# A change to a kernel

A Trainium2 kernel in Tile for eight cores. Each change is traced through the code before it is run; then its result is given, and at the end why.

## The inputs

From the reference program:

~~~python
kernel_name = 'mk_adj_ffn_d1_adj_r2_20ecc3'
~~~

The reference program's inputs, by name, type and shape, before any split over the cores:

~~~text
x: bfloat16 [128, 128, 128]
adj: bfloat16 [128, 128, 128]
L0_gnn_e_weight: bfloat16 [128, 128]
L0_gnn_Wx: bfloat16 [128, 128]
L0_gnn_Wh: bfloat16 [128, 128]
L0_gnn_b: bfloat16 [128]
L0_ffn_gate_w: bfloat16 [128, 16]
L0_ffn_gate_b: bfloat16 [16]
L0_ffn_w1: bfloat16 [16, 128, 256]
L0_ffn_b1: bfloat16 [16, 256]
L0_ffn_w2: bfloat16 [16, 256, 128]
L0_ffn_b2: bfloat16 [16, 128]
L0_ffn_gamma: bfloat16 [128]
L0_ffn_beta: bfloat16 [128]
~~~

## The kernel

This version passes the check below.

~~~python
import contextlib
from concourse import mybir, masks
import concourse.bass as bass
BF = mybir.dt.bfloat16
F32 = mybir.dt.float32
ALU = mybir.AluOpType
ACTF = mybir.ActivationFunctionType
ENG = mybir.EngineType
NB = 16
L = 128
D = 128
NE = 16
S = 8
NCH = L // S
SP_ = 32
NA = 10
NXP = 5
NSEM = 16
def input_shard_spec():
    cores = ("core_a", "core_b", "hbm")
    return {"x": (cores, None, None), "adj": (cores, None, None)}
def kernel(tc, ins, outs):
    nc = tc.nc
    x, adj = ins["x"], ins["adj"]
    out = outs[0]
    st = contextlib.ExitStack()
    with st:
        st.enter_context(tc.manual_schedule())
        cst = st.enter_context(tc.tile_pool(name="cst", bufs=1))
        wk = st.enter_context(tc.tile_pool(name="wk", bufs=3))
        big = st.enter_context(tc.tile_pool(name="big", bufs=3))
        hp = st.enter_context(tc.tile_pool(name="hp", bufs=5))
        dr = st.enter_context(tc.tile_pool(name="dr", bufs=3, space=bass.MemoryType.DRAM))
        ppx = st.enter_context(tc.tile_pool(name="ppx", bufs=2, space=bass.MemoryType.PSUM))
        ppz = st.enter_context(tc.tile_pool(name="ppz", bufs=3, space=bass.MemoryType.PSUM))
        ppo = st.enter_context(tc.tile_pool(name="ppo", bufs=1, space=bass.MemoryType.PSUM))
        ppt = st.enter_context(tc.tile_pool(name="ppt", bufs=2, space=bass.MemoryType.PSUM))
        x_l = cst.tile([128, NB, D], BF, name="x_l")
        g_l = cst.tile([128, NB, L], BF, name="g_l")
        ew = cst.tile([128, 128], BF, name="ew")
        wx = cst.tile([128, 128], BF, name="wx")
        wh = cst.tile([128, 128], BF, name="wh")
        bvec = cst.tile([128, 1], BF, name="bvec")
        gw = cst.tile([128, NE], BF, name="gw")
        b2 = cst.tile([128, D], BF, name="b2")
        gam = cst.tile([128, D], BF, name="gam")
        bet = cst.tile([128, D], BF, name="bet")
        gbt = cst.tile([128, NE], BF, name="gbt")
        w1 = cst.tile([128, NE, 256], BF, name="w1")
        w1a = cst.tile([128, NE, 256], BF, name="w1a")
        x_t = cst.tile([128, NCH, D], BF, name="x_t")
        w2 = cst.tile([128, NE, 2, D], BF, name="w2")
        def ld_x(c):
            def f():
                nc.sync.dma_start(out=x_t[:, c, :], in_=x[:, c * S:(c + 1) * S, :].rearrange("b t d -> b (t d)"))
            return f
        for q in range(4):
            bs = slice(q * 4, q * 4 + 4)
            nc.sync.dma_start(out=x_l[:, bs, :], in_=x[bs].rearrange("b l d -> l b d"))
            nc.sync.dma_start(out=g_l[:, bs, :], in_=adj[bs].rearrange("b l d -> l b d"))
        nc.scalar.dma_start(out=ew[:], in_=ins["L0_gnn_e_weight"][:, :])
        nc.scalar.dma_start(out=wx[:], in_=ins["L0_gnn_Wx"][:, :])
        warm = cst.tile([128, 1], F32, name="warm")
        nc.vector.memset(warm[:], 0.0)
        nc.scalar.activation(warm[:], warm[:], ACTF.Tanh)
        nc.sync.dma_start(out=bvec[:], in_=ins["L0_gnn_b"][:].rearrange("(p o) -> p o", o=1))
        nc.sync.dma_start(out=wh[:], in_=ins["L0_gnn_Wh"][:, :])
        nc.sync.dma_start(out=gw[:], in_=ins["L0_ffn_gate_w"][:, :])
        for c in range(4):
            ld_x(c)()
        nc.sync.dma_start(out=w1[:], in_=ins["L0_ffn_w1"].rearrange("e h f -> h e f"))
        nc.sync.dma_start(out=w1a[127:128, :, :], in_=ins["L0_ffn_b1"].rearrange("(o e) f -> o e f", o=1))
        nc.sync.dma_start(out=gbt[:], in_=ins["L0_ffn_gate_b"][:].partition_broadcast(128))
        nc.sync.dma_start(out=bet[:], in_=ins["L0_ffn_beta"][:].partition_broadcast(128))
        nc.sync.dma_start(out=w2[:], in_=ins["L0_ffn_w2"].rearrange("e (a p) h -> p e a h", p=128))
        nc.vector.memset(b2[:], 0.0)
        nc.sync.dma_start(out=b2[0:NE, :], in_=ins["L0_ffn_b2"][:, :])
        nc.sync.dma_start(out=gam[:], in_=ins["L0_ffn_gamma"][:].partition_broadcast(128))
        idf = cst.tile([128, 128], F32, name="idf")
        masks.make_identity(nc, idf[:])
        half = cst.tile([128, 4], F32, name="half")
        nc.gpsimd.memset(half[:], 0.5)
        nhalf = cst.tile([128, 1], F32, name="nhalf")
        nc.gpsimd.memset(nhalf[:], -0.5)
        h0 = cst.tile([128, NB], BF, name="h0")
        nc.vector.memset(h0[:], 0.0)
        ones = cst.tile([128, 512], BF, name="ones")
        nc.vector.memset(ones[:], 1.0)
        Gp = [cst.tile([128, 128], BF, name=f"Gp{i}") for i in range(2)]
        xa = [cst.tile([128, 128], BF, name=f"xa{i}") for i in range(2)]
        for i in range(2):
            nc.vector.memset(Gp[i][:], 0.0)
            nc.vector.memset(xa[i][:], 1.0)
        cmat = cst.tile([128, 128], BF, name="cmat")
        nc.vector.tensor_scalar(cmat[:], idf[:], 1.0 / 128, None, ALU.subtract)
        idb = cst.tile([128, 128], BF, name="idb")
        nc.vector.tensor_copy(idb[:], idf[:])
        amat = cst.tile([128, 128], BF, name="amat")
        nc.gpsimd.affine_select(out=amat[:], in_=idb[:], compare_op=ALU.is_ge, fill=-1.0, base=126,
                                pattern=[[0, 128]], channel_multiplier=-1)
        rmat = cst.tile([128, 128], BF, name="rmat")
        nc.vector.tensor_copy(rmat[:], idb[:])
        nc.vector.memset(rmat[:, 127:128], -1.0)
        nc.gpsimd.affine_select(out=rmat[:], in_=rmat[:], compare_op=ALU.is_ge, fill=0.0, base=126,
                                pattern=[[0, 128]], channel_multiplier=-1)
        bdiag = cst.tile([128, 128], BF, name="bdiag")
        igh = cst.tile([128, 128 + NE], BF, name="igh")
        nc.vector.tensor_copy(igh[:, 0:128], idf[:])
        gl = cst.tile([128, NE], BF, name="gl")
        W = cst.tile([128, 128], BF, name="W")
        xT = cst.tile([128, NCH, 128], BF, name="xT")
        P_sb = cst.tile([128, L, NB], BF, name="P_sb")
        def rsq(o, v):
            nc.gpsimd.tensor_scalar(o, v, 1e-5, None, ALU.add)
            nc.gpsimd.tensor_tensor(o, o, nhalf[:], ALU.pow)
        pst = {}
        def fuse_w():
            p_e = ppt.tile([128, 128], F32, name="pt", tag="pt")
            nc.tensor.matmul(p_e[:], lhsT=ew[:], rhs=cmat[:], start=True, stop=True)
            ewT = cst.tile([128, 128], BF, name="ewT")
            nc.scalar.copy(ewT[:], p_e[:])
            p_w = ppt.tile([128, 128], F32, name="pt", tag="pt")
            nc.tensor.matmul(p_w[:], lhsT=ewT[:], rhs=wx[:], start=True, stop=True)
            nc.scalar.copy(W[:], p_w[:])
        def prep_stats(q):
            mv = wk.tile([128, 4, 2], F32, name="mv", bufs=4)
            sums = wk.tile([128, 4], F32, name="sums", bufs=4)
            rs = wk.tile([128, 4], F32, name="rs", bufs=4)
            pst[q] = mv, sums, rs
            stt = wk.tile([128, 4, 6], F32, name="stt", bufs=4)
            for j in range(4):
                nc.vector.bn_stats(stt[:, j, :], x_l[:, q * 4 + j, :])
            for j in range(4):
                nc.vector.bn_aggr(mv[:, j, :], stt[:, j, :])
            nc.gpsimd.tensor_scalar(rs[:], mv[:, :, 1], 1e-5, None, ALU.add)
            nc.gpsimd.tensor_tensor(rs[:], rs[:], half[:], ALU.pow)
            for j in range(4):
                junk = wk.tile([128, L], BF, name="junk")
                nc.scalar.activation(junk[:], g_l[:, q * 4 + j, :], ACTF.Copy, accum_out=sums[:, j:j + 1])
        def prep_agg(q):
            bs = slice(q * 4, q * 4 + 4)
            mv, sums, rs = pst[q]
            ri = wk.tile([128, 4], F32, name="ri", bufs=4)
            nc.vector.scalar_tensor_tensor(ri[:], sums[:], 1e-7, rs[:], ALU.max, ALU.mult)
            rr = wk.tile([128, 4], F32, name="rr", bufs=4)
            nc.vector.reciprocal(rr[:], ri[:])
            pz = ppz.tile([128, 4, 128], F32, name="pz", tag="pz")
            xs = wk.tile([128, 4, D], BF, name="xs", bufs=4)
            nc.vector.tensor_tensor(xs[:], x_l[:, bs, :], rr[:].unsqueeze(2).to_broadcast([128, 4, D]), ALU.mult)
            for j in range(4):
                nc.tensor.matmul(pz[:, j, :], lhsT=xs[:, j, :], rhs=g_l[:, q * 4 + j, :], start=True, stop=True)
            if q < 3:
                nc.scalar.copy(P_sb[:, :, bs], pz[:].rearrange("p b m -> p m b"))
            else:
                nc.scalar.copy(P_sb[:, 0:SP_, bs], pz[:, :, 0:SP_].rearrange("p b m -> p m b"))
                nc.vector.tensor_copy(P_sb[:, SP_:, bs], pz[:, :, SP_:].rearrange("p b m -> p m b"))
        yT = {}
        psx = {}
        def scan_bias(k):
            def f():
                p = ppx.tile([128, SP_, NB], F32, name="px", tag="px")
                psx[k] = p
                nc.tensor.matmul(p[:], lhsT=bdiag[:], rhs=ones[:], start=True, stop=False, skip_group_check=True)
            return f
        def scan_pre(k, lo=0, hi=SP_):
            def f():
                nc.tensor.matmul(psx[k][:, lo:hi, :], lhsT=W[:], rhs=P_sb[:, k * SP_ + lo:k * SP_ + hi, :],
                                 start=False, stop=False, skip_group_check=True)
            return f
        prep_stats(0)
        prep_stats(1)
        fuse_w()
        prep_agg(0)
        prep_stats(2)
        prep_agg(1)
        prep_stats(3)
        nc.vector.tensor_scalar(bdiag[:], idf[:], bvec[:, 0:1], None, ALU.mult)
        scan_bias(0)()
        prep_agg(2)
        prep_agg(3)
        units = []
        def add(key, fn):
            units.append((key, len(units), fn))
        def aug_gate():
            p = ppt.tile([128, NE], F32, name="pt", tag="pt")
            nc.tensor.matmul(p[:], lhsT=cmat[:], rhs=gw[:], start=True, stop=True)
            nc.vector.tensor_copy(igh[:, 128:], p[:])
            nc.vector.tensor_tensor(gl[:], p[:], igh[:, 128:], ALU.subtract)
        def aug_w1(e):
            def f():
                p = ppz.tile([128, 256], F32, name="pz", tag="pz")
                nc.tensor.matmul(p[:], lhsT=amat[:], rhs=w1[:, e, :], start=True, stop=True)
                nc.vector.tensor_copy(w1a[0:127, e, :], p[0:127, :])
            return f
        def tr_x(c):
            def f():
                p = ppt.tile([128, 128], BF, name="pt", tag="pt")
                nc.tensor.transpose(p[:], x_t[:, c, :], idb[:])
                nc.vector.tensor_copy(xT[:, c, :], p[:])
            return f
        def scan_step(t):
            def f():
                c, tl = divmod(t, S)
                if tl == 0:
                    yT[c] = big.tile([128, NB, S], BF, name="yT", bufs=5)
                if t == 0:
                    hprev = h0[:]
                else:
                    pc, ptl = divmod(t - 1, S)
                    hprev = yT[pc][:, :, ptl]
                ps = psx[t // SP_][:, t % SP_, :]
                nc.tensor.matmul(ps, lhsT=wh[:], rhs=hprev, start=False, stop=True, skip_group_check=True)
            return f
        def scan_act(t):
            def f():
                c, tl = divmod(t, S)
                nc.scalar.activation(yT[c][:, :, tl], psx[t // SP_][:, t % SP_, :], ACTF.Tanh)
            return f
        ev = [dr.tile([8, 128, D], BF, name=f"ev{c}", bufs=1) for c in range(NCH)]
        osb = [cst.tile([128, D], BF, name=f"osb{c}") for c in range(NCH)]
        env = {c: {} for c in range(NCH)}
        po_all = ppo.tile([128, 2, D], F32, name="po")
        cc = st.enter_context(tc.collective(replica_groups=[list(range(8))],
                                            shared_outs=[e[:] for e in ev], sems=NSEM))
        def stage_a(c, ab):
            e_ = env[c]
            def a0():
                p = ppt.tile([128, 128 + NE], F32, name="pt", tag="pt")
                yf = yT[c][:].rearrange("p b t -> p (b t)")
                pg = p[:, 128:]
                nc.tensor.matmul(p[:], lhsT=yf, rhs=igh[:], start=True, stop=False, skip_group_check=True)
                nc.tensor.matmul(pg, lhsT=yf, rhs=gl[:], start=False, stop=False, skip_group_check=True)
                nc.tensor.matmul(pg, lhsT=xT[:, c, :], rhs=igh[:, 128:], start=False, stop=False, skip_group_check=True)
                nc.tensor.matmul(pg, lhsT=xT[:, c, :], rhs=gl[:], start=False, stop=True, skip_group_check=True)
                e_["p"] = p
            def a1():
                x1 = e_["x1"] = wk.tile([128, D], F32, name="x1", bufs=3)
                nc.vector.tensor_tensor(x1[:], e_["p"][:, 0:128], x_t[:, c, :], ALU.add)
            def a2():
                stt = e_["st"] = wk.tile([128, 6], F32, name="st1")
                nc.vector.bn_stats(stt[:], e_["x1"][:])
            def a3():
                mv = e_["mv"] = wk.tile([128, 2], F32, name="mv1")
                nc.vector.bn_aggr(mv[:], e_["st"][:])
            def a4():
                r = e_["r"] = wk.tile([128, 1], F32, name="r1")
                rsq(r[:], e_["mv"][:, 1:2])
            def a4b():
                e_["x1b"] = wk.tile([128, D], F32, name="x1b", bufs=6)
                nc.gpsimd.tensor_tensor(e_["x1b"][:], e_["x1"][:], bet[:], ALU.add)
            def a5():
                lg = e_["lg"] = wk.tile([128, NE], F32, name="lg")
                nc.vector.scalar_tensor_tensor(lg[:], e_["p"][:, 128:], e_["r"][:, 0:1], gbt[:], ALU.mult, ALU.add)
            def a6():
                mx = e_["mx"] = wk.tile([128, 8], F32, name="mx")
                nc.vector.max(mx[:], e_["lg"][:])
            def a7():
                nc.vector.tensor_scalar(xa[c % 2][:, 0:127], e_["x1"][:, 0:127], e_["mv"][:, 0:1], e_["r"][:, 0:1],
                                        ALU.subtract, ALU.mult)
            def a8():
                ctr = e_["ctr"] = wk.tile([128, 1], F32, name="ctr")
                mx = e_["mx"]
                nc.vector.tensor_scalar(ctr[:], mx[:, 0:1], mx[:, 1:2], -0.5, ALU.add, ALU.mult)
            def a9():
                msk = e_["msk"] = wk.tile([128, NE], F32, name="msk")
                nc.vector.tensor_scalar(msk[:], e_["lg"][:], e_["mx"][:, 1:2], 0.5, ALU.is_ge, ALU.mult)
            def a10():
                th = e_["th"] = wk.tile([128, NE], F32, name="th")
                nc.scalar.activation(th[:], e_["lg"][:], ACTF.Tanh, bias=e_["ctr"][:, 0:1])
            def a11():
                nc.vector.scalar_tensor_tensor(Gp[c % 2][:, 0:NE], e_["th"][:], 1.0, e_["msk"][:], ALU.add, ALU.mult)
            def a12():
                p2 = ppt.tile([128, 128], BF, name="pt", tag="pt")
                nc.tensor.transpose(p2[:], xa[c % 2][:], idb[:])
                e_["p2"] = p2
            def a13():
                e_["xaT"] = big.tile([128, 128], BF, name="xaT", bufs=5)
                nc.scalar.copy(e_["xaT"][:], e_["p2"][:])
            def a14():
                p = ppt.tile([128, 128], BF, name="pt", tag="pt")
                nc.tensor.transpose(p[:], Gp[c % 2][:], idb[:])
                e_["p3"] = p
            def a15():
                e_["GT"] = big.tile([128, 128], BF, name="GT", bufs=5)
                nc.scalar.copy(e_["GT"][:], e_["p3"][:])
            def a16():
                wbc = e_["wbc"] = big.tile([128, NE, 128], BF, name="wbc", bufs=3)
                scr = dr.tile([NE, 128], BF, name="scr")
                nc.sync.dma_start(out=scr[:], in_=e_["GT"][0:NE, :])
                nc.sync.dma_start(out=wbc[:].rearrange("p e t -> p (e t)"),
                                  in_=scr[:].rearrange("e t -> (e t)").partition_broadcast(128))
            loose = (0.05, 0.5, 0.9, 1.3, 1.5, 2.3, 3.4, 3.7, 3.75, 4.1, 4.15, 4.4, 4.9, 5.3, 5.5, 6.4, 6.8, 7.0)
            fast = ((0.05, a0), (0.4, a1), (0.65, a2), (0.95, a3), (1.15, a4), (1.9, a4b), (2.1, a5), (2.35, a6),
                         (2.4, a7), (2.7, a8), (2.75, a9), (2.95, a10), (2.9, a12), (3.2, a13), (3.4, a11),
                         (3.6, a14), (3.8, a15), (4.1, a16))
            for (d, f), dl in zip(fast, loose):
                add(ab + (d if c < 2 else dl), f)
        def XS(c, i):
            def f():
                if i == 0:
                    env[c]["xs"] = big.tile([128, NA, 128], BF, name="xse", bufs=3)
                n = NA - NXP
                en, a, b = ((nc.vector, 0, n), (nc.gpsimd, n, n + 2), (nc.gpsimd, n + 2, NA))[i]
                en.tensor_tensor(env[c]["xs"][:, a:b, :], env[c]["wbc"][:, a:b, :],
                                 env[c]["xaT"][:].unsqueeze(1).to_broadcast([128, b - a, 128]), ALU.mult)
            return f
        ga = []
        for i in range(0, NA, 2):
            ga.append(("A", [(i, 0), (i, 1), (i + 1, 0), (i + 1, 1)]))
        d0 = NA
        gd = [("D", [(d0 + k, 0) for k in range(4)]), ("D", [(d0 + k, 1) for k in range(4)]),
              ("D", [(d0 + 4, 0), (d0 + 5, 0), (d0 + 4, 1), (d0 + 5, 1)])]
        groups = [gd[0], ga[0], gd[1], ga[1], ga[2], gd[2], ga[3], ga[4]]
        def Z(c, g, k):
            def f():
                kind, blk = groups[g]
                e_ = env[c]
                if k == 0:
                    e_["pz", g] = ppz.tile([128, 4, 128], F32, name="pz", tag="pz")
                    e_["h", g] = hp.tile([128, 4, 128], BF, name="h")
                pz, h = e_["pz", g], e_["h", g]
                lo, hi = 2 * k, 2 * k + 2
                for j in range(lo, hi):
                    e, f_ = blk[j]
                    rhs = e_["xaT"][:] if kind == "D" else e_["xs"][:, e, :]
                    nc.tensor.matmul(pz[:, j, :], lhsT=w1a[:, e, f_ * 128:(f_ + 1) * 128], rhs=rhs,
                                     start=True, stop=True)
            return f
        def RELU(c, g, k):
            def f():
                kind, blk = groups[g]
                e_ = env[c]
                pz, h = e_["pz", g], e_["h", g]
                e0 = blk[0][0]
                if kind == "A":
                    nc.scalar.activation(h[:, 2 * k:2 * k + 2, :], pz[:, 2 * k:2 * k + 2, :], ACTF.Relu)
                elif blk[0][1] != blk[3][1]:
                    nc.vector.scalar_tensor_tensor(h[:, 2 * k:2 * k + 2, :], pz[:, 2 * k:2 * k + 2, :], 0.0,
                                                   e_["wbc"][:, e0:e0 + 2, :], ALU.max, ALU.mult)
                elif k == 0:
                    nc.vector.scalar_tensor_tensor(h[:], pz[:], 0.0, e_["wbc"][:, e0:e0 + 4, :], ALU.max, ALU.mult)
            return f
        def M2(c, g, k):
            def f():
                kind, blk = groups[g]
                e_ = env[c]
                po = po_all[:, c % 2, :]
                if g == 0 and k == 0:
                    nc.tensor.matmul(po, lhsT=e_["GT"][:], rhs=b2[:], start=True, stop=False, skip_group_check=True)
                    nc.tensor.matmul(po, lhsT=e_["xaT"][:], rhs=rmat[:], start=False, stop=False,
                                     skip_group_check=True)
                h = e_["h", g]
                for j in (2 * k, 2 * k + 1):
                    e, f_ = blk[j]
                    nc.tensor.matmul(po, lhsT=h[:, j, :], rhs=w2[:, e, f_, :],
                                     start=False, stop=(g == 7 and j == 3), skip_group_check=True)
            return f
        def stage_o(c, lb):
            e_ = env[c]
            def l0():
                y2 = e_["y2"] = wk.tile([128, D], F32, name="y2")
                nc.scalar.copy(y2[:], po_all[:, c % 2, :])
            def l1():
                stt = e_["st2"] = wk.tile([128, 6], F32, name="st2")
                nc.vector.bn_stats(stt[:], e_["y2"][:])
            def l2():
                mv = e_["mv2"] = wk.tile([128, 2], F32, name="mv2")
                nc.vector.bn_aggr(mv[:], e_["st2"][:])
            def l3():
                r = e_["r2"] = wk.tile([128, 1], F32, name="r2")
                rsq(r[:], e_["mv2"][:, 1:2])
            def l4():
                o1 = e_["o1"] = wk.tile([128, D], F32, name="o1")
                nc.vector.scalar_tensor_tensor(o1[:], e_["y2"][:], e_["mv2"][:, 0:1], gam[:],
                                               ALU.subtract, ALU.mult)
            def l5():
                nc.vector.scalar_tensor_tensor(osb[c][:], e_["o1"][:], e_["r2"][:, 0:1], e_["x1b"][:],
                                               ALU.mult, ALU.add)
            for d, f in ((0, l0), (0.3, l1), (0.7, l2), (0.9, l3), (1.3, l4), (2.6, l5), (3.0, SEND(c)),
                         (8.0, STORE(c))):
                add(lb + d, f)
        pend = {}
        def SEND(c):
            def f():
                k = c * NSEM // NCH
                pend[k] = pend.get(k, 0) + cc.remote_dma_broadcast_einops(
                    ev[c][:], osb[c][:], remote_sem=cc.sems[k], repeat="R p f -> S R p f")
                if c == NCH - 1 or (c + 1) * NSEM // NCH != k:
                    cc.wait_inc(cc.sems[k], pend[k], acquire=[ev[d][:] for d in range(NCH) if d * NSEM // NCH == k])
            return f
        def STORE(c):
            def f():
                nc.sync.dma_start(out=out[:, c * S:(c + 1) * S, :].rearrange("n t d -> n (t d)"),
                                  in_=ev[c][:].rearrange("r (b t) d -> (r b) (t d)", t=S))
            return f
        TF = 5.1
        T0 = 0.455
        f0 = S * T0 + 9.8
        n0 = int(f0 / T0)
        t1 = (f0 + (NCH - 1) * TF - 21 - n0 * T0) / (L - n0)
        def ts(n):
            return n * T0 if n <= n0 else n0 * T0 + (n - n0) * t1
        add(-0.5, scan_pre(0, 0, 8))
        add(-0.1, scan_pre(0, 8, SP_))
        add(-0.05, aug_gate)
        for c in range(4):
            add(0.1 + c * 0.3, tr_x(c))
        for c in range(4, NCH):
            add(ts(c * S) - 8, ld_x(c))
            add(ts(c * S), tr_x(c))
        for i in range(16):
            add((1.5 + i * 0.45), aug_w1((i + 10) % 16))
        for k in range(1, L // SP_):
            add(ts(k * SP_) - 6, scan_bias(k))
            add(ts(k * SP_) - 5, scan_pre(k))
        for t in range(L):
            add(ts(t), scan_step(t))
            add(ts(t) + 0.2, scan_act(t))
        for c in range(NCH):
            fb = f0 + c * TF
            ab = max(ts((c + 1) * S) + (0 if c < 2 else 0.3), fb - 16)
            stage_a(c, ab)
            for i in range(3):
                add(max(ab + (9.2 if c < 2 else 12.0), fb - 3) + 0.9 * max(0, i - 1), XS(c, i))
            G8 = TF / 8
            for g in range(8):
                for k in range(2):
                    add(fb + G8 * (g + 1.02 + 0.42 * k), RELU(c, g, k))
                    add(fb + G8 * (g + k / 2), Z(c, g, k))
                    add(fb + G8 * (3.1 + g * 0.9 + k * 0.45), M2(c, g, k))
            stage_o(c, fb + G8 * 9.9)
        units.sort(key=lambda u: (u[0], u[1]))
        for _, _, fn in units:
            fn()
~~~

## The check

Each version is built for the chip and then run in the instruction-level simulator with its race detector on. The run must end, and the outputs must be finite and agree with the reference within bounds. A version can fail by a data race, a semaphore race, a deadlock, NaN or inf, wrong values, a read of memory that it has not written, or a refusal by the build. The simulator fills memory that was never written with NaN and refuses most reads of bytes that still belong to an earlier tile. Tile gives a tile its slot at its first write; tiles of one tag take their slots in the order in which the code first writes them, while other ready work may be reordered; a deadlock over slots is found when the kernel is built.

## Change 1, to the kernel above

~~~diff
--- before.py
+++ after.py
@@ -33,8 +33,8 @@
         dr = st.enter_context(tc.tile_pool(name="dr", bufs=3, space=bass.MemoryType.DRAM))
         ppx = st.enter_context(tc.tile_pool(name="ppx", bufs=2, space=bass.MemoryType.PSUM))
         ppz = st.enter_context(tc.tile_pool(name="ppz", bufs=3, space=bass.MemoryType.PSUM))
-        ppo = st.enter_context(tc.tile_pool(name="ppo", bufs=1, space=bass.MemoryType.PSUM))
-        ppt = st.enter_context(tc.tile_pool(name="ppt", bufs=2, space=bass.MemoryType.PSUM))
+        ppo = st.enter_context(tc.tile_pool(name="ppo", bufs=2, space=bass.MemoryType.PSUM))
+        ppt = st.enter_context(tc.tile_pool(name="ppt", bufs=1, space=bass.MemoryType.PSUM))
         x_l = cst.tile([128, NB, D], BF, name="x_l")
         g_l = cst.tile([128, NB, L], BF, name="g_l")
         ew = cst.tile([128, 128], BF, name="ew")
@@ -66,12 +66,14 @@
         nc.sync.dma_start(out=bvec[:], in_=ins["L0_gnn_b"][:].rearrange("(p o) -> p o", o=1))
         nc.sync.dma_start(out=wh[:], in_=ins["L0_gnn_Wh"][:, :])
         nc.sync.dma_start(out=gw[:], in_=ins["L0_ffn_gate_w"][:, :])
-        for c in range(4):
+        for c in range(8):
             ld_x(c)()
         nc.sync.dma_start(out=w1[:], in_=ins["L0_ffn_w1"].rearrange("e h f -> h e f"))
         nc.sync.dma_start(out=w1a[127:128, :, :], in_=ins["L0_ffn_b1"].rearrange("(o e) f -> o e f", o=1))
         nc.sync.dma_start(out=gbt[:], in_=ins["L0_ffn_gate_b"][:].partition_broadcast(128))
         nc.sync.dma_start(out=bet[:], in_=ins["L0_ffn_beta"][:].partition_broadcast(128))
+        for c in range(8, NCH):
+            ld_x(c)()
         nc.sync.dma_start(out=w2[:], in_=ins["L0_ffn_w2"].rearrange("e (a p) h -> p e a h", p=128))
         nc.vector.memset(b2[:], 0.0)
         nc.sync.dma_start(out=b2[0:NE, :], in_=ins["L0_ffn_b2"][:, :])
@@ -192,11 +194,12 @@
                 nc.tensor.matmul(p[:], lhsT=amat[:], rhs=w1[:, e, :], start=True, stop=True)
                 nc.vector.tensor_copy(w1a[0:127, e, :], p[0:127, :])
             return f
-        def tr_x(c):
-            def f():
-                p = ppt.tile([128, 128], BF, name="pt", tag="pt")
-                nc.tensor.transpose(p[:], x_t[:, c, :], idb[:])
-                nc.vector.tensor_copy(xT[:, c, :], p[:])
+        def tr_x(i):
+            def f():
+                p = ppz.tile([128, 4, 128], BF, name="pz", tag="pz")
+                for j in range(4):
+                    nc.tensor.transpose(p[:, j, :], x_t[:, 4 * i + j, :], idb[:])
+                nc.vector.tensor_copy(xT[:, 4 * i:4 * i + 4, :], p[:])
             return f
         def scan_step(t):
             def f():
@@ -216,10 +219,11 @@
                 c, tl = divmod(t, S)
                 nc.scalar.activation(yT[c][:, :, tl], psx[t // SP_][:, t % SP_, :], ACTF.Tanh)
             return f
+        TF = 5.0
+        G8 = TF / 8
         ev = [dr.tile([8, 128, D], BF, name=f"ev{c}", bufs=1) for c in range(NCH)]
         osb = [cst.tile([128, D], BF, name=f"osb{c}") for c in range(NCH)]
         env = {c: {} for c in range(NCH)}
-        po_all = ppo.tile([128, 2, D], F32, name="po")
         cc = st.enter_context(tc.collective(replica_groups=[list(range(8))],
                                             shared_outs=[e[:] for e in ev], sems=NSEM))
         def stage_a(c, ab):
@@ -236,6 +240,9 @@
             def a1():
                 x1 = e_["x1"] = wk.tile([128, D], F32, name="x1", bufs=3)
                 nc.vector.tensor_tensor(x1[:], e_["p"][:, 0:128], x_t[:, c, :], ALU.add)
+            def a1b():
+                pg = e_["pg"] = wk.tile([128, NE], F32, name="pg")
+                nc.scalar.copy(pg[:], e_["p"][:, 128:])
             def a2():
                 stt = e_["st"] = wk.tile([128, 6], F32, name="st1")
                 nc.vector.bn_stats(stt[:], e_["x1"][:])
@@ -250,7 +257,7 @@
                 nc.gpsimd.tensor_tensor(e_["x1b"][:], e_["x1"][:], bet[:], ALU.add)
             def a5():
                 lg = e_["lg"] = wk.tile([128, NE], F32, name="lg")
-                nc.vector.scalar_tensor_tensor(lg[:], e_["p"][:, 128:], e_["r"][:, 0:1], gbt[:], ALU.mult, ALU.add)
+                nc.vector.scalar_tensor_tensor(lg[:], e_["pg"][:], e_["r"][:, 0:1], gbt[:], ALU.mult, ALU.add)
             def a6():
                 mx = e_["mx"] = wk.tile([128, 8], F32, name="mx")
                 nc.vector.max(mx[:], e_["lg"][:])
@@ -282,25 +289,26 @@
                 e_["p3"] = p
             def a15():
                 e_["GT"] = big.tile([128, 128], BF, name="GT", bufs=5)
-                nc.scalar.copy(e_["GT"][:], e_["p3"][:])
+                nc.vector.tensor_copy(e_["GT"][:], e_["p3"][:])
             def a16():
                 wbc = e_["wbc"] = big.tile([128, NE, 128], BF, name="wbc", bufs=3)
                 scr = dr.tile([NE, 128], BF, name="scr")
                 nc.sync.dma_start(out=scr[:], in_=e_["GT"][0:NE, :])
                 nc.sync.dma_start(out=wbc[:].rearrange("p e t -> p (e t)"),
                                   in_=scr[:].rearrange("e t -> (e t)").partition_broadcast(128))
-            loose = (0.05, 0.5, 0.9, 1.3, 1.5, 2.3, 3.4, 3.7, 3.75, 4.1, 4.15, 4.4, 4.9, 5.3, 5.5, 6.4, 6.8, 7.0)
-            fast = ((0.05, a0), (0.4, a1), (0.65, a2), (0.95, a3), (1.15, a4), (1.9, a4b), (2.1, a5), (2.35, a6),
-                         (2.4, a7), (2.7, a8), (2.75, a9), (2.95, a10), (2.9, a12), (3.2, a13), (3.4, a11),
-                         (3.6, a14), (3.8, a15), (4.1, a16))
-            for (d, f), dl in zip(fast, loose):
-                add(ab + (d if c < 2 else dl), f)
+            fast = ((0.05, a0), (0.4, a1), (0.38, a1b), (0.65, a2), (0.95, a3), (1.15, a4), (1.9, a4b), (2.1, a5),
+                    (2.35, a6), (2.4, a7), (2.7, a8), (2.75, a9), (2.95, a10), (2.9, a12), (3.2, a13), (3.4, a11),
+                    (3.6, a14), (3.8, a15), (4.1, a16))
+            slots = ((3.3, a0), (4.0, a1), (3.7, a1b), (4.65, a2), (5.0, a3), (5.2, a4), (7.8, a4b), (7.15, a5),
+                     (7.5, a6), (7.65, a7), (8.1, a8), (8.3, a9), (9.04, a10), (8.4, a12), (9.4, a13), (10.0, a11),
+                     (10.4, a14), (10.9, a15), (11.3, a16))
+            for (d, f), (ds, _) in zip(fast, slots):
+                add(ab + d if c < 3 else slot(8 * (c - 3) + ds), f)
         def XS(c, i):
             def f():
                 if i == 0:
                     env[c]["xs"] = big.tile([128, NA, 128], BF, name="xse", bufs=3)
-                n = NA - NXP
-                en, a, b = ((nc.vector, 0, n), (nc.gpsimd, n, n + 2), (nc.gpsimd, n + 2, NA))[i]
+                en, a, b = ((nc.gpsimd, 0, 2), (nc.gpsimd, 2, NXP), (nc.vector, NXP, NA))[i]
                 en.tensor_tensor(env[c]["xs"][:, a:b, :], env[c]["wbc"][:, a:b, :],
                                  env[c]["xaT"][:].unsqueeze(1).to_broadcast([128, b - a, 128]), ALU.mult)
             return f
@@ -344,7 +352,9 @@
             def f():
                 kind, blk = groups[g]
                 e_ = env[c]
-                po = po_all[:, c % 2, :]
+                if g == 0 and k == 0:
+                    e_["po"] = ppo.tile([128, D], F32, name="po")
+                po = e_["po"][:]
                 if g == 0 and k == 0:
                     nc.tensor.matmul(po, lhsT=e_["GT"][:], rhs=b2[:], start=True, stop=False, skip_group_check=True)
                     nc.tensor.matmul(po, lhsT=e_["xaT"][:], rhs=rmat[:], start=False, stop=False,
@@ -359,7 +369,7 @@
             e_ = env[c]
             def l0():
                 y2 = e_["y2"] = wk.tile([128, D], F32, name="y2")
-                nc.scalar.copy(y2[:], po_all[:, c % 2, :])
+                nc.scalar.copy(y2[:], e_["po"][:])
             def l1():
                 stt = e_["st2"] = wk.tile([128, 6], F32, name="st2")
                 nc.vector.bn_stats(stt[:], e_["y2"][:])
@@ -376,9 +386,9 @@
             def l5():
                 nc.vector.scalar_tensor_tensor(osb[c][:], e_["o1"][:], e_["r2"][:, 0:1], e_["x1b"][:],
                                                ALU.mult, ALU.add)
-            for d, f in ((0, l0), (0.3, l1), (0.7, l2), (0.9, l3), (1.3, l4), (2.6, l5), (3.0, SEND(c)),
-                         (8.0, STORE(c))):
-                add(lb + d, f)
+            for d, f in ((11.3, l0), (12.35, l1), (13.05, l2), (13.35, l4), (14.6, l3), (16.6, l5), (17.3, SEND(c)),
+                         (26, STORE(c))):
+                add(lb + G8 * d, f)
         pend = {}
         def SEND(c):
             def f():
@@ -393,21 +403,18 @@
                 nc.sync.dma_start(out=out[:, c * S:(c + 1) * S, :].rearrange("n t d -> n (t d)"),
                                   in_=ev[c][:].rearrange("r (b t) d -> (r b) (t d)", t=S))
             return f
-        TF = 5.1
         T0 = 0.455
         f0 = S * T0 + 9.8
         n0 = int(f0 / T0)
-        t1 = (f0 + (NCH - 1) * TF - 21 - n0 * T0) / (L - n0)
+        def slot(x):
+            return f0 + G8 * x
         def ts(n):
-            return n * T0 if n <= n0 else n0 * T0 + (n - n0) * t1
+            return n * T0 if n <= n0 else slot(n - n0 + 0.47)
         add(-0.5, scan_pre(0, 0, 8))
         add(-0.1, scan_pre(0, 8, SP_))
         add(-0.05, aug_gate)
-        for c in range(4):
-            add(0.1 + c * 0.3, tr_x(c))
-        for c in range(4, NCH):
-            add(ts(c * S) - 8, ld_x(c))
-            add(ts(c * S), tr_x(c))
+        for i in range(4):
+            add(0.1 + i * 2.5, tr_x(i))
         for i in range(16):
             add((1.5 + i * 0.45), aug_w1((i + 10) % 16))
         for k in range(1, L // SP_):
@@ -415,20 +422,20 @@
             add(ts(k * SP_) - 5, scan_pre(k))
         for t in range(L):
             add(ts(t), scan_step(t))
-            add(ts(t) + 0.2, scan_act(t))
+            add(ts(t) + (0.2 if t <= n0 else 0.41 * G8), scan_act(t))
         for c in range(NCH):
             fb = f0 + c * TF
-            ab = max(ts((c + 1) * S) + (0 if c < 2 else 0.3), fb - 16)
+            ab = ts((c + 1) * S) + 0.35 * min(c, 2)
             stage_a(c, ab)
-            for i in range(3):
-                add(max(ab + (9.2 if c < 2 else 12.0), fb - 3) + 0.9 * max(0, i - 1), XS(c, i))
-            G8 = TF / 8
+            for i in range(2):
+                add(max(ab + 9.0, fb - 5 * G8) + 0.9 * i, XS(c, i))
+            add(fb + 2.2 * G8, XS(c, 2))
             for g in range(8):
                 for k in range(2):
                     add(fb + G8 * (g + 1.02 + 0.42 * k), RELU(c, g, k))
                     add(fb + G8 * (g + k / 2), Z(c, g, k))
-                    add(fb + G8 * (3.1 + g * 0.9 + k * 0.45), M2(c, g, k))
-            stage_o(c, fb + G8 * 9.9)
+                    add(fb + G8 * (g + 3.25 + k / 2), M2(c, g, k))
+            stage_o(c, fb)
         units.sort(key=lambda u: (u[0], u[1]))
         for _, _, fn in units:
             fn()
~~~

### Trace

1. The diff in order.
- Pools: `ppo` goes from 1 to 2 buffers, `ppt` from 2 to 1.
- `ld_x`: all 16 loads into `x_t` are issued at the start, on `nc.sync`.
- `tr_x(i)`: four transposes go into one `pz` tile, with one copy to `xT[:, 4i:4i+4]`.
- `TF` becomes 5.0, `G8` moves up, and `po_all` is removed.
- `a1b` adds a copy of the gate columns to `pg`, which `a5` reads.
- `a15` moves from scalar to vector. `slots` replaces `loose`, for c >= 3.
- `XS`: gpsimd takes 0:2 and 2:5, vector 5:10.
- `M2` makes a `po` tile per chunk, and `l0` reads it.
- `stage_o`, `ts`, `ab` and the keys of XS, M2 and the scan are retimed.

2. PSUM space. `ppx` 2 + `ppz` 3 + `ppo` 2 + `ppt` 1 = 8 tiles of one bank each, and the Trainium skill gives 8 banks per partition. A `tr_x` tile takes 4*128*2 = 1024 bytes, and `po` 512 bytes. It fits exactly.

3. Constants. `f0` = 8*0.455 + 9.8 = 13.44, `n0` = int(29.54) = 29, and `G8` = 0.625. `slot(x)` = 13.44 + 0.625x. `slot` is defined after `stage_a`'s body but before the loop that calls it, so the name is bound. `fast` and `slots` each hold 19 entries in the same function order, so the `zip` pairs them rightly.

4. Can `ppt` with one slot close a cycle? The users are `fuse_w`, `aug_gate`, `a0`, `a12` and `a14`. It is enough that each tile's last reader is written before the next tile's first write. `fuse_w` and `aug_gate` copy out inside the same function.
For c = 0, ab = 3.64: `a0` 3.69, `a1b` 4.02, `a1` 4.04, `a12` 6.54, `a13` 6.84, `a14` 7.24, `a15` 7.44. For c = 1, ab = 7.63, so `a0` is at 7.68, after 7.44; its `a15` is at 11.43. For c = 2, ab = 11.62: `a0` 11.67, `a15` 15.42. For c = 3, `a0` is at slot 3.3 = 15.50, after 15.42.
From there the slots read 3.3, readers 3.7 and 4.0, `a12` 8.4, `a13` 9.4, `a14` 10.4, `a15` 10.9, and the next `a0` at 11.3. Every release is written before the next request; the smallest gap, 15.42 to 15.50, still holds.

5. Does `a0` for c >= 3 come after its scan? `yT[3]` ends with t = 31: `ts(31)` = slot 2.47, `scan_act` at slot 2.88, `a0` at 3.3. For c = 4, t = 39 ends at slot 10.88 and `a0` is at 11.3; the spacing of 8 repeats to c = 15. At the seam, `ts(29)` = 13.195 with its act at 13.395, and `ts(30)` = slot 1.47 = 14.36. Scan order is kept.

6. `px` slots. `scan_bias(1)` is at 15.61 - 6 = 9.61, the second slot. `scan_bias(2)` is at 29.61, and px 0 was last read by `scan_act(31)` at 15.24. `scan_bias(3)` is at 49.61, and px 1 was last read at 35.24. No request comes ahead of its release.

7. `tr_x`. It runs at 0.1, 2.6, 5.1 and 7.6; `x_t` is filled by DMAs written before. `a0(0)` reads `xT[:,0]` at 3.69, `a0(4)` much later, so the writer always comes first. Do four transposes in one bank harm each other? The Trainium skill says a 2-byte transpose overwrites and clears the bank's bits, not data; here each has unit step and an even count, and nothing accumulates in the tile. The output dtype equals the input dtype.

8. `pz` slots. `Z(c,g,0)` is at g, the last RELU at g + 1.44, and the group two later at g + 2. At most two tiles live. `tr_x` and `aug_w1` open and empty theirs inside one function, all by 8.25, before 13.44.

9. `po`. `M2(c,0,0)` is at 3.25 and the last M2 at 10.75. The next chunk's first is at 11.25, before `l0(c)` at 11.3: does the next `start=True` wait on, or damage, the unread sum? It takes the other buffer, whose reader `l0(c-1)` was written at 3.3 on the same scale. The Trainium skill confines the clearing to the matmul's own bank, and the two tiles have separate banks. M2 keys increase with g and k, so the opening matmuls come first and `stop` falls on the last.

10. `h`, five slots. First written at g + 1.02, last read by M2 at g + 3.75; the tile five groups on is written at g + 6.02. M2 at g + 3.25 follows both RELU halves, at g + 1.44 at latest.

11. XS ranges. 0:2, 2:5 and 5:10 cover NA = 10. For c = 0, part 0 is at 12.64, part 1 at 13.54, part 2 at slot 2.2. Z of experts 0 and 1 is at slot 1 = 14.07, 2 and 3 at slot 3, 4 and 5 at slot 4, later ones from slot 6. For c = 3, parts 0 and 1 start at slots 19 and 20.44 against fb at slot 24, and `a16(3)` at 11.3 has already given `wbc`. The operands are SBUF, legal on gpsimd.

12. `pg`. `a1b` on scalar copies `p[:, 128:]` after `a0`, and `a5` reads it at 2.1 against 0.38, or slot 7.15 against 3.7. Do scalar and vector collide in the `pt` bank? The Trainium skill counts read against read as a collision, but Tile orders two engines on one bank of a tile. The copy stays F32, so the gate is unchanged.

13. Long-lived tiles. `x1b`, six buffers: written at slot 8(c-3)+7.8, last read by `l5` at 8c+16.6; number c+6 is written at 8c+31.8. `wbc`, three: last read at 8c+6.44, number c+3 at 8c+11.3. `GT` and `xaT`, five: last reads at 8c+3.25 and 8c+5.5, their reuse past 8c+25. `x1` is done by slot 7.8 of its chunk.

14. Output. `l4` needs `mv2` (13.05) and runs at 13.35; `l3` at 14.6, `l5` at 16.6, SEND at 17.3, STORE at 26. SEND(c+1) at 25.3 now precedes STORE(c). Each has its own `ev`, `osb` and `cc.sems[k]`, since k = c, and `wait_inc` with `acquire` is written before its STORE. Cross-core waits depend only on work written earlier on every core, so no ring forms.

15. Weighing. Every operand is legal, every first write precedes its reads, and slot pools release in written order. The riskiest new access is `a0` of chunk 3 taking the single `pt` slot, closed by `a15(2)` at 15.42 standing before 15.50; next is `po` reopened before `l0`, closed by `bufs=2`. The internals of the collective are not printed, a small remainder. The forecast is a pass.

Verdict before the run: it passes the check (chance of passing: 88 in 100).

### Result

The version passed the check.

## Why change 1 passed

A near version deadlocked:

~~~text
concourse.bass_interp.DeadlockException: Deadlock detected!
Tile pt_534 (needed by I-535, InstMatmult from kernel.py::235) is waiting for a slot of tag 'pt' (without tag= or offset=, a tile's tag is its name) of pool 'ppt' (bufs=1); all of that tag's slots are held by pt_530.
If the tiles on a line above must be live at the same time, raise bufs= for their tag or give some of them another tag.
Core 0, ins I-536, InstMatmult from kernel.py::236 deadlocked waiting for instruction I-535, InstMatmult from kernel.py::235 to start in instruction I-536
[cut]
~~~

From that version to this one:

~~~diff
--- before.py
+++ after.py
@@ -426,5 +426,5 @@
         for c in range(NCH):
             fb = f0 + c * TF
-            ab = ts((c + 1) * S)
+            ab = ts((c + 1) * S) + 0.35 * min(c, 2)
             stage_a(c, ab)
             for i in range(2):
~~~

The likeliest place to break is tag `pt`, which now has one slot (`ppt`, `bufs=1`). Rule, from the message and the stated check: a tag's tiles are first written in code order, so it is safe to write the held tile's last reader before the next tile's first write; written after it, under `manual_schedule`, the reader cannot free the slot if on its own engine it stands behind work that waits for something behind that write.

Across chunks that means `a15(c)` before `a0(c+1)`. `ab = ts((c + 1) * S) + 0.35 * min(c, 2)` keeps it: `a15(0)` at 3.64 + 3.8 = 7.44, `a0(1)` at 7.63 + 0.05 = 7.68; `a15(1)` at 11.43, `a0(2)` at 11.67; `a15(2)` at 15.42, `a0(3)` at slot 3.3 = 15.50. Later chunks have slot 10.9 against 11.3.

Without the 0.35 term, `ab` is 7.28 for chunk 1. `a14(0)` opens its tile at 7.24, `a0(1)` asks for a slot at 7.33, and `a15(0)`, the reader that would free it, comes at 7.44 on vector, behind the `aug_w1` copy at 7.35, whose matmul stands behind `a0(1)` on the tensor engine. The message fits: `pt_534`, needed by matmul I-535, waits for the only slot, "held by pt_530". I-536, the following matmul, waits for I-535. The message gives lines, not stage names: the diff's hunk header puts `def a1():` at line 240, so lines 235 and 236 are the first two matmuls of `a0`. The chunk and the holder follow from the keys: the first `a0` to ask while a `pt` tile is still unread is `a0(1)`, and the tile then open is that of `a14(0)`. Chunks 1 and 2 would cross too (10.97 against 11.08; not run). The deadlock is found at build, so that version never reaches a chip.

The trace in hindsight. Step 4 decided it: it sets 7.44 before 7.68 and 11.43 before 11.67, the order the near version reverses. Its smallest gap, 15.42 to 15.50, recounts as about 0.08. Step 15 puts that seam first; without the offset it would be wider (14.72 to 15.50), so the near run broke at another seam, by the keys first at chunk 0 to 1, which step 4 also covers. Step 14 leans partly on collective internals not printed; the settled rule that `wait_inc` only declares, and that later uses of the acquired buffers wait, agrees with it. The pass settles the slot doubts of steps 4, 6, 8 and 9 for the build and the simulator.

To carry over. When a PSUM tag drops to one buffer and stages are ordered by computed keys, list for each pair of neighbouring chunks the key of the last reader against that of the next first write, above all in the early chunks that use a different timetable.
